# A change to a kernel

A Trainium2 kernel in raw Bass. Each change is traced through the code before it is run; then its result is given, and at the end why.

## The inputs

From the reference program:

~~~python
kernel_name = 'mk_flamingo_gated_d2_seqx_r4_70f2af'
~~~

The reference program's inputs, by name, type and shape:

~~~text
x: float32 [4, 512, 256]
ctx_1024: float32 [4, 64, 256]
mask_1x1xSxS2_ik0: int32 [1, 1, 512, 64]
g_xattn: float32 [2]
g_ffn: float32 [2]
L0_xattn_Wq: float32 [256, 256]
L0_xattn_Wk: float32 [256, 256]
L0_xattn_Wv: float32 [256, 256]
L0_xattn_Wo: float32 [256, 256]
L0_ffn_Wr: float32 [256, 8]
L0_ffn_br: float32 [8]
L0_ffn_W1: float32 [8, 256, 1024]
L0_ffn_b1: float32 [8, 1024]
L0_ffn_W2: float32 [8, 1024, 512]
L0_ffn_b2: float32 [8, 512]
L0_ffn_W3: float32 [8, 512, 256]
L0_ffn_b3: float32 [8, 256]
L1_xattn_Wq_w: float32 [256, 256]
L1_xattn_Wq_b: float32 [256]
L1_xattn_Wk_w: float32 [256, 256]
L1_xattn_Wk_b: float32 [256]
L1_xattn_Wv_w: float32 [256, 256]
L1_xattn_Wv_b: float32 [256]
L1_xattn_Wo_w: float32 [256, 256]
L1_xattn_Wo_b: float32 [256]
L1_ffn_gate_w: float32 [2, 256]
L1_ffn_w1: float32 [2, 256, 1024]
L1_ffn_b1: float32 [2, 1024]
L1_ffn_w2: float32 [2, 1024, 256]
L1_ffn_b2: float32 [2, 256]
L1_ffn_sw1: float32 [256, 1024]
L1_ffn_sb1: float32 [1024]
L1_ffn_sw2: float32 [1024, 256]
L1_ffn_sb2: float32 [256]
~~~

## The kernel

This version passes the check below. Parts that the changes do not touch are left out, as marked.

~~~python
import numpy as np
from contextlib import ExitStack
import concourse.bass as bass
from concourse import mybir
F32 = mybir.dt.float32
F32R = mybir.dt.float32r
BF16 = mybir.dt.bfloat16
I32 = mybir.dt.int32
ALU = mybir.AluOpType
ACT = mybir.ActivationFunctionType
AX = mybir.AxisListType
B, S, D = 4, 512, 256
KEYS = 64
HEADS = 16
HD = D // HEADS
P = 128
T = B * S
NT = T // P
TB = S // P
C = D // P
# ... lines 21 to 30 left out
MASKED = -1e9 * HD ** 0.5
SCALE = HD ** -0.5
# ... lines 33 to 44 left out
def normalise(nc, pool, mv, half, tmp, rstd, shift, step, count):
# ... lines 46 to 51 left out
    for _ in range(3):
        link(nc.gpsimd.tensor_tensor(tmp, rstd, rstd, ALU.mult))
        link(nc.gpsimd.tensor_tensor(tmp, tmp, half, ALU.mult))
        link(nc.gpsimd.tensor_scalar(tmp, tmp, 1.5, None, ALU.add))
        link(nc.gpsimd.tensor_tensor(rstd, tmp, rstd, ALU.mult))
    link(nc.gpsimd.tensor_tensor(shift, mv[:, :, 0], rstd, ALU.mult))
    return nc.gpsimd.tensor_scalar(shift, shift, -1.0, None, ALU.mult), count
def normalise_on_vector(nc, dve, mv, var, tmp, rstd, shift, step, q):
# ... lines 60 to 65 left out
    link(nc.vector.tensor_tensor(tmp, rstd, rstd, ALU.mult))
    link(nc.vector.tensor_tensor(tmp, tmp, var, ALU.mult))
    link(nc.vector.scalar_tensor_tensor(out=tmp, in0=tmp, scalar=-10.0 / 3.0, in1=tmp, op0=ALU.add, op1=ALU.mult))
    link(nc.vector.scalar_tensor_tensor(out=rstd, in0=tmp, scalar=5.0, in1=rstd, op0=ALU.add, op1=ALU.mult))
    link(nc.vector.scalar_tensor_tensor(out=tmp, in0=rstd, scalar=-27.0 / 1024.0, in1=rstd, op0=ALU.mult, op1=ALU.mult))
    link(nc.vector.tensor_tensor(tmp, tmp, var, ALU.mult))
    link(nc.vector.scalar_tensor_tensor(out=rstd, in0=tmp, scalar=9.0 / 16.0, in1=rstd, op0=ALU.add, op1=ALU.mult))
    return nc.vector.scalar_tensor_tensor(out=shift, in0=mv[:, :, 0], scalar=-1.0, in1=rstd, op0=ALU.mult, op1=ALU.mult)
# ... lines 74 to 89 left out
def sigmoid_attention(nc, k, io):
# ... lines 91 to 97 left out
    with ctx:
        def sb(name, shape, dt=F32):
            return ctx.enter_context(nc.sbuf_tensor(f"a_{name}", shape, dt))
# ... lines 101 to 103 left out
        w_raw, ctx_raw = k["w_raw"], k["ctx_raw"]
        later = [k[n][:].rearrange("p b c n -> p (b c n)") for n in ("kz_hi", "kz_lo")]
        w_hi, w_lo = (t[:, 0:4 * C * D].rearrange("p (w c d) -> p w c d", w=4, c=C) for t in later)
        kT = sb("kT", [P, C, B, KEYS])
        kz_hi, kz_lo = (sb(n, [P, C, B, PAIRS // C, 2, KEYS], F32R) for n in ("kz_hi", "kz_lo"))
        odd = sb("odd", [P, 2])
        vz = k["vz"]
        head = k["head"]
        ln_st, ln_mv, ln_var, ln_tmp, ln_rstd, ln_shift = head.tiles
        ln_half = sb("ln_half", [P, TB])
        last_tmp, last_step = sb("last_tmp", [P, TB]), sem("last_step")
        xq = sb("xq", [P, TB, D])
# ... lines 116 to 119 left out
        ctx_hi, ctx_lo = (sb(n, [P, C, B, 2, KEYS], F32R) for n in ("ctx_hi", "ctx_lo"))
# ... lines 121 to 131 left out
        vp_done, vz_ok, vz0, kz0 = sem("vp_done"), sem("vz_ok"), sem("vz0"), sem("kz0")
# ... lines 133 to 141 left out
        s_top, s_eq, s_tot = sb("s_top", [P, 2]), sb("s_eq", [P, 1, E0]), head.upto[:, 0:1]
        star_ok, base_ok, ex_ld, et_done, et_ok = (sem(n) for n in ("star_ok", "base_ok", "ex_ld", "et_done", "et_ok"))
        ex = xq[:, 0:HALVES, :]
        early = k["early"]
        WK, WV, WQ, WO = range(4)
        KZ = C * B * QUADS * 2 * KEYS
# ... lines 148 to 153 left out
        def _(sp):
            sp.dma_start(k["x"][:, 0:TB, :], io["x"][0]).then_inc(x_ld[0], 16)
            sp.dma_start(ctx_raw[:], io["ctx"]).then_inc(k["ctx_ld"], 16)
            sp.dma_start(w_raw[:, WK], io["wa"][0][:, WK]).then_inc(wk_ld, 16)
            sp.dma_start(w_raw[:, WV:], io["wa"][0][:, WV:]).then_inc(k["wa_ld"], 16)
# ... lines 159 to 173 left out
            sp.dma_start(w_raw[:], io["wa"][1]).then_inc(k["wa_ld"], 16)
# ... lines 175 to 179 left out
        def _(pool):
# ... lines 181 to 186 left out
            nc.gpsimd.affine_select(out=k["head_rows"][:], in_=k["head_rows"][:], compare_op=ALU.is_ge, fill=0.0,
                                    base=0, pattern=[[-HD, HPC]], channel_multiplier=1).then_inc(i_ok, 1)
            pool.wait_ge(i_ok, 5)
            nc.gpsimd.affine_select(out=k["head_rows"][:], in_=k["head_rows"][:], compare_op=ALU.is_ge, fill=0.0,
                                    base=HD - 1, pattern=[[HD, HPC]], channel_multiplier=-1).then_inc(mk_ok, 1)
# ... lines 192 to 196 left out
            def normalised(q, b, out, done, tiles=range(TB)):
                for i in tiles:
                    last = nc.gpsimd.tensor_scalar(out[:, i, :], k["x"][:, b * TB + i, :], ln_rstd[:, q, i:i + 1], ln_shift[:, q, i:i + 1],
# ... lines 200 to 209 left out
            normalised(0, 0, xq, n0_ok, range(HALF, TB))
            nc.gpsimd.memset(vz[:], 0.0).then_inc(vz0, 1)
# ... lines 212 to 222 left out
            for q in range(1, LAST):
                b, kind = NORMS[q]
                if kind == 0:
                    pool.wait_ge(mv_ok, q + 1)
                    last, steps = normalise(nc, pool, ln_mv[:, q], ln_half[:], ln_tmp[:],
                                            ln_rstd[:, q], ln_shift[:, q], ln_step, steps)
# ... lines 229 to 231 left out
                    normalised(q, b, xq, n1_ok)
# ... lines 233 to 249 left out
        def _(act):
# ... lines 251 to 274 left out
            nc.scalar.activation(ctx_hi[:], ctx_raw[:, :, :, None, :].to_broadcast([P, C, B, 2, KEYS]), ACT.Copy).then_inc(ctxh_ok, 1)
            act.wait_ge(wk_ld, 16)
            def weights_hi(w):
                nc.scalar.activation(w_hi[:, w], w_raw[:, w], ACT.Copy).then_inc(wh_ok, 1)
            def normalised(q, b, out, done):
                for i in range(HALF):
                    last = nc.scalar.activation(out[:, i, :], k["x"][:, b * TB + i, :], ACT.Identity,
                                                bias=ln_shift[:, q, i:i + 1], scale=ln_rstd[:, q, i:i + 1])
# ... lines 283 to 285 left out
            normalised(0, 0, xq, n0_ok)
# ... lines 287 to 295 left out
            nc.scalar.activation(kT[:].rearrange("p c b n -> p c (b n)"), ps[:, 4:6, 0:B * KEYS], ACT.Copy).then_inc(kT_ok, 1)
# ... lines 297 to 299 left out
            def spread(j):
                for a in range(2):
                    r = slice(2 * HD * j, 2 * HD * (j + 1))
# ... lines 303 to 342 left out
        def _(dve):
            def statistics(b, kind):
# ... lines 345 to 356 left out
                nc.vector.tensor_scalar(ln_rstd[:, q].bitcast(I32), ln_var[:].bitcast(I32), -0.5, float(RSQRT_SEED),
                                        ALU.mult, ALU.add).then_inc(mv_ok, 1)
                dve.wait_ge(mv_ok, q + 1)
                if kind or not b:
                    normalise_on_vector(nc, dve, ln_mv[:, q], ln_var[:], last_tmp[:], ln_rstd[:, q], ln_shift[:, q], last_step,
# ... lines 362 to 400 left out
            def place(b, bank):
                dve.wait_ge(r_ranked, b + 1)
                ranks = ps[:, bank, 0:TB * E0].rearrange("p (t e) -> p t e", e=E0)
                if b in (0, 2):
                    link(nc.vector.tensor_copy(head.upto[:, b // 2], ps[:, bank, TB * E0:(TB + 1) * E0]))
# ... lines 406 to 421 left out
            def weights_lo(n, w):
                dve.wait_ge(wh_ok, n + 1)
                nc.vector.tensor_tensor(w_lo[:, w], w_raw[:, w], f32(w_hi[:, w]), ALU.subtract).then_inc(wl_ok, 1)
# ... lines 425 to 429 left out
            nc.vector.tensor_tensor(ctx_lo[:].rearrange("p c b t n -> p (c b) t n"),
                                    ctx_raw[:].rearrange("p c b n -> p (c b) n")[:, :, None, :].to_broadcast([P, C * B, 2, KEYS]),
# ... lines 432 to 435 left out
            def spread_lo(j):
                for a in range(2):
                    dve.wait_ge(kzh_ok, 2 * j + a + 1)
                    r = slice(2 * HD * j, 2 * HD * (j + 1))
# ... lines 440 to 453 left out
            for b in range(B):
                dve.wait_ge(vp_done, C * (b % C + 1))
                src = ps[:, 6 + b % C, b // C * D:(b // C + 1) * D].rearrange("p (j a d) -> p j a d", a=2, d=HD)
                for a in range(2):
                    r = slice(a * KEYS, (a + 1) * KEYS)
                    last = nc.vector.tensor_copy(vz[r, b, :, a * HD:(a + 1) * HD], src[r, :, a, :])
                last.then_inc(vz_ok, 1)
# ... lines 461 to 486 left out
        def _(pe):
            def input_T(b):
# ... lines 489 to 495 left out
                for c in range(C):
                    for i in range(TB):
                        last = nc.tensor.transpose(ps[:, c, i * P:(i + 1) * P], xq[:, i, c * P:(c + 1) * P], k["ident"][:])
                last.then_inc(t1_done, 1)
            def q_proj(b):
# ... lines 501 to 505 left out
                for m in range(C):
                    for c in range(C):
                        w = slice(m * P, (m + 1) * P)
# ... lines 509 to 511 left out
            def project(b):
                pe.wait_ge(ol_ok, C * (b + 1))
                pe.wait_ge(wl_ok, 4)
                for i in range(TB):
# ... lines 516 to 519 left out
                    for c in range(C):
                        t = slice(i * P, (i + 1) * P)
# ... lines 522 to 553 left out
            def weighted(b, c):
                pe.wait_ge(p_ok, b * PAIRS + (c + 1) * QUADS)
                if b == 0:
                    pe.wait_ge(vz_ok, B)
                if b:
                    pe.wait_ge(ol_ok, C * (b - 1) + c + 1)
                for j in range(QUADS):
                    last = nc.tensor.matmul(ps[2 * HD * j:2 * HD * (j + 1), 6 + c, :], vz[:, b, c * QUADS + j, :],
# ... lines 562 to 587 left out
            for m in range(C):
                for c in range(C):
                    w = slice(m * P, (m + 1) * P)
                    last = mm3(nc, ps[:, 4 + m, 0:B * KEYS], w_hi[:, WK, c, w], w_lo[:, WK, c, w],
# ... lines 592 to 595 left out
            for b in (0, 2, 1, 3):
# ... lines 597 to 599 left out
                last.then_inc(vp_done, 1)
# ... lines 601 to 684 left out
            last = self.nc.tensor.matmul(self.bank(M1 + m), self.w2[:, m, j], self.h1[:, j], start=j == 0, stop=j == M1 - 1)
        last.then_inc(self.done, 1)
    def third_layer(self, pe, parts):
        pe.wait_ge(self.w3_ld, 16)
        for j in parts:
            pe.wait_ge(self.gelu_ok, M1 + j + 1)
            for t in range(HALVES):
                last = self.nc.tensor.matmul(self.result(t), self.h2[:, j, t * P:(t + 1) * P], self.w3[:, j],
                                             start=j == 0, stop=j == M2 - 1)
                if j == M2 - 1:
                    last.then_inc(self.y_done, 1)
    def gelu(self, act, chunks):
        for m in chunks:
            if m == 0:
                act.wait_ge(self.b_ld, 16)
            if m == M1:
                act.wait_ge(self.rows_out, 1)
            act.wait_ge(self.done, m + 1)
            self.nc.scalar.activation(self.hidden(m), self.bank(m), ACT.Gelu, bias=self.be[:, m:m + 1]).then_inc(self.gelu_ok, 1)
class Head:
    AHEAD = 2
    NORMS = 2 * B
    def __init__(self, nc, k, sb, stack):
        def sem(name):
            return stack.enter_context(nc.semaphore(f"h_{name}"))
        self.nc, self.k = nc, k
        self.xq = None
        self.st, self.mv = sb("ln_st", [P, TB, 6]), sb("ln_mv", [P, self.NORMS, TB, 2])
        self.var, self.tmp = (sb(n, [P, TB]) for n in ("ln_var", "ln_tmp"))
        self.rstd, self.shift = (sb(n, [P, self.NORMS, TB]) for n in ("ln_rstd", "ln_shift"))
        self.upto = sb("rows_upto", [P, self.AHEAD, E0])
        self.yg_ok = [sem(f"yg_ok{b}") for b in range(B)]
        self.xa_ok, self.n1_ok, self.t1_done = sem("xa_ok"), sem("n1_ok"), sem("t1_done")
        self.bn_ok, self.mv_ok, self.rs_ok, self.ln_step = (sem(n) for n in ("bn_ok", "mv_ok", "rs_ok", "ln_step"))
    @property
    def tiles(self):
        return self.st, self.mv, self.var, self.tmp, self.rstd, self.shift
    def gather(self, pool, b):
        for t in range(b * TB, (b + 1) * TB):
            pool.indirect_dma_start(out=self.k["xn"][:, t, :], out_offset=None, in_=self.k["ys0"],
                                    in_offset=bass.IndirectOffsetOnAxis(ap=self.k["back0"][:, t:t + 1], axis=0)).then_inc(self.yg_ok[b], 16)
    def add_rows(self, dve, b):
        dve.wait_ge(self.yg_ok[b], 16 * TB)
        xb = self.k["x"][:, b * TB:(b + 1) * TB, :]
        self.nc.vector.scalar_tensor_tensor(out=xb, in0=self.k["xn"][:, b * TB:(b + 1) * TB, :], scalar=self.k["tg"][:, 2:3],
                                            in1=xb, op0=ALU.mult, op1=ALU.add).then_inc(self.xa_ok, 1)
    def sums(self, dve, b, q):
        nc = self.nc
        if q == b:
            dve.wait_ge(self.xa_ok, b + 1)
        for i in range(TB):
            last = nc.vector.bn_stats(self.st[:, i, :], self.k["x"][:, b * TB + i, :])
        last.then_inc(self.bn_ok, 1)
# ... lines 738 to 741 left out
    def norm_chain(self, dve, q):
# ... lines 743 to 746 left out
        nc.vector.tensor_scalar(self.rstd[:, q].bitcast(I32), self.var[:].bitcast(I32), -0.5, float(RSQRT_SEED),
                                ALU.mult, ALU.add).then_inc(self.mv_ok, 1)
        dve.wait_ge(self.mv_ok, q + 1)
        normalise_on_vector(nc, dve, self.mv[:, q], self.var[:], self.tmp[:], self.rstd[:, q], self.shift[:, q],
                            self.ln_step, q).then_inc(self.rs_ok, 1)
        dve.wait_ge(self.rs_ok, q + 1)
    def first_norm(self, dve):
        for i in range(TB):
            last = self.nc.vector.tensor_scalar(self.xq[:, i, :], self.k["x"][:, i, :], self.rstd[:, 0, i:i + 1],
                                                self.shift[:, 0, i:i + 1], ALU.mult, ALU.add)
        last.then_inc(self.n1_ok, 1)
def softmax_attention(nc, k, io):
    NORMS = [(0, 0), (1, 0), (2, 0), (3, 0), (0, 1), (1, 1), (2, 1), (3, 1)]
    NTH = {n: i for i, n in enumerate(NORMS)}
    TICKS = NT + 2 * TB + 3
    FIRST = {NT: 0, NT + 3: 1, NT + 6: 2}
    SECOND = {NT + 1: 0, NT + 5: 1, NT + 7: 2}
    assert len(FIRST) == DRAIN_UNITS
    W1_AT = [12, 15]
    ROWS_AT = {NT - TB: 0, NT: 1, NT + 3: 2, NT + 2 * TB - 1: 3}
    LOGITS = [0, 2, 2, 2]
    ctx = ExitStack()
    with ctx:
        def sb(name, shape, dt=F32):
            return ctx.enter_context(nc.sbuf_tensor(f"s_{name}", shape, dt))
        def sem(name):
            return ctx.enter_context(nc.semaphore(f"s_{name}"))
        kz_hi, kz_lo, vz, w_raw = k["kz_hi"], k["kz_lo"], k["vz"], k["w_raw"]
        w_hi, w_lo = sb("w_hi", [P, 2, C, D], F32R), sb("w_lo", [P, 2, C, D], F32R)
        head = k["head"]
        ln_rstd, ln_shift, xq = head.rstd, head.shift, sb("xq", [P, TB, D])
        qT_hi, qT_lo = sb("qT_hi", [P, 2, C, S], F32R), sb("qT_lo", [P, 2, C, S], F32R)
        oT_hi, oT_lo = sb("oT_hi", [P, C, S], F32R), sb("oT_lo", [P, C, S], F32R)
        bq, bo = sb("bq", [P, C]), sb("bo", [P, D])
        bo_hi, bo_lo, ones_r = sb("bo_hi", [P, D], F32R), sb("bo_lo", [P, D], F32R), sb("ones_r", [P, P], F32R)
        rw, rw_hi, rw_lo = sb("rw", [P, C, E1]), sb("rw_hi", [P, C, E1], F32R), sb("rw_lo", [P, C, E1], F32R)
        mask_i, cap = sb("mask_i", [P, TB, KEYS], I32), sb("cap", [P, TB, KEYS])
        sc = sb("sc", [P, 3, HEADS, KEYS])
        top = sb("top", [P, 2, HEADS])
        pT = sb("pT", [P, PAIRS, S])
        den, rden = sb("den", [P, 2, HEADS]), sb("rden", [P, 2, HEADS])
        u32 = xq
        uh_hi, uh_lo = (t[:].rearrange("p a c s -> p (a c s)").rearrange("p (m n) -> p m n", n=SLOT) for t in (qT_hi, qT_lo))
        c_ld, cst_ok, cap_ok, bo0 = sem("c_ld"), sem("cst_ok"), sem("cap_ok"), sem("bo0")
        wh_ok, wl_ok = sem("wh_ok"), sem("wl_ok")
        yg_ok, xa_ok, n1_ok, rs_ok, t1_done = head.yg_ok, head.xa_ok, head.n1_ok, head.rs_ok, head.t1_done
        th1_ok, tl1_ok, wq_ok = (sem(n) for n in ("th1_ok", "tl1_ok", "wq_ok"))
        n2_ok, t2_done, th2_ok, tl2_ok = (sem(n) for n in ("n2_ok", "t2_done", "th2_ok", "tl2_ok"))
        q_done, qh_ok, ql_ok = sem("q_done"), sem("qh_ok"), sem("ql_ok")
        s_done, cl_ok, mx_ok, sub_ok, p_ok, den_ok, sum_ok, nm_ok = (
            sem(n) for n in ("s_done", "cl_ok", "mx_ok", "sub_ok", "p_ok", "den_ok", "sum_ok", "nm_ok"))
        pt_done, pc_ok, pv_done, oh_ok, ol_ok = (sem(n) for n in ("pt_done", "pc_ok", "pv_done", "oh_ok", "ol_ok"))
        y_done, y_used, lg_done, lg_ok = (sem(n) for n in ("y_done", "y_used", "lg_done", "lg_ok"))
        fb_ld, f1_ld, f2_ld = sem("fb_ld"), [sem(f"f1_ld{h}") for h in range(2)], [sem(f"f2_ld{h}") for h in range(2)]
        f1h_ok, f1l_ok, f2h_ok, f2l_ok = (sem(n) for n in ("f1h_ok", "f1l_ok", "f2h_ok", "f2l_ok"))
        u_hb, u_relu, u_hh, u_hl, u_y, u_used = (sem(n) for n in ("u_hb", "u_relu", "u_hh", "u_hl", "u_y", "u_used"))
        WQ, WO = range(2)
        ps = k["ps"]
        gate, gate_ok = sb("gate", [P, 2]), sem("gate_ok")
        bv, v_ld, twice_ok, vp_done, vz_ok = sb("bv", [P, D]), sem("v_ld"), sem("twice_ok"), sem("vp_done"), sem("vz_ok")
        twice = sc[:, 2].rearrange("p h n -> p (h n)").rearrange("p (c b t n) -> p c b t n", c=C, b=B, t=2)
        def value_rows(b):
            return ps[:, 4 + b % 2, b // 2 * D:(b // 2 + 1) * D]
# ... lines 810 to 813 left out
        def _(sp):
# ... lines 815 to 819 left out
            sp.dma_start(bv[:], io["bv"]).then_inc(v_ld, 16)
# ... lines 821 to 828 left out
        def _(pool):
# ... lines 830 to 836 left out
            head.gather(pool, 2)
            pool.wait_ge(yg_ok[2], 16 * TB)
            head.gather(pool, 3)
            for n in range(NT + 1):
                if n < NT:
                    pool.wait_ge(mx_ok, n + 1)
                    nc.gpsimd.tensor_tensor(sc[:, n % 3], sc[:, n % 3], top[:, n % 2, :, None].to_broadcast([P, HEADS, KEYS]),
                                            ALU.subtract).then_inc(sub_ok, 1)
                if 1 <= n < NT + 1:
                    pool.wait_ge(sum_ok, n)
                    nc.gpsimd.tensor_tensor(sc[:, (n - 1) % 3], sc[:, (n - 1) % 3],
                                            rden[:, (n - 1) % 2, :, None].to_broadcast([P, HEADS, KEYS]), ALU.mult).then_inc(nm_ok, 1)
# ... lines 849 to 857 left out
        def _(act):
            def norm(b, kind, out, done):
                q = NTH[b, kind]
                act.wait_ge(rs_ok, q + 1)
                for i in range(TB):
                    last = nc.scalar.activation(out[:, i, :], k["x"][:, b * TB + i, :], ACT.Identity,
                                                bias=ln_shift[:, q, i:i + 1], scale=ln_rstd[:, q, i:i + 1])
                last.then_inc(done, 1)
            def norm_1(b):
                if b:
                    act.wait_ge(t1_done, b)
                norm(b, 0, xq, n1_ok)
# ... lines 870 to 888 left out
            nc.scalar.activation(w_hi[:, WO], w_raw[:, 2 + WO], ACT.Copy).then_inc(wh_ok, 1)
# ... lines 890 to 930 left out
        def _(dve):
            def sums(b, kind):
                head.sums(dve, b, NTH[b, kind])
            def norm_chain(b, kind):
                head.norm_chain(dve, NTH[b, kind])
            def transposed_lo(b, th, tl):
                dve.wait_ge(th, b + 1)
                nc.vector.tensor_tensor(k["xT_lo"][:, :, b * S:(b + 1) * S], ps[:, 0:2, :],
                                        f32(k["xT_hi"][:, :, b * S:(b + 1) * S]), ALU.subtract).then_inc(tl, 1)
            def q_lo(b):
                for m in range(C):
                    dve.wait_ge(qh_ok, C * b + m + 1)
                    last = nc.vector.scalar_tensor_tensor(out=qT_lo[:, b % 2, m], in0=ps[:, 2 + m, :], scalar=bq[:, m:m + 1],
                                                          in1=f32(qT_hi[:, b % 2, m]), op0=ALU.add, op1=ALU.subtract)
                last.then_inc(ql_ok, 1)
            def bounded(n):
                dve.wait_ge(s_done, n + 1)
                if n >= 3:
                    dve.wait_ge(pt_done, n - 2)
                nc.vector.scalar_tensor_tensor(out=sc[:, n % 3], in0=ps[:, 6:8, :].rearrange("p c (h n) -> p (c h) n", h=HPC), scalar=MASKED,
                                               in1=cap[:, n % TB, None, :].to_broadcast([P, HEADS, KEYS]),
                                               op0=ALU.max, op1=ALU.min).then_inc(cl_ok, 1)
                dve.wait_ge(cl_ok, n + 1)
                if n >= 2:
                    dve.wait_ge(sub_ok, n - 1)
                nc.vector.tensor_reduce(top[:, n % 2], sc[:, n % 3], AX.X, ALU.max).then_inc(mx_ok, 1)
            def reciprocals(n):
                dve.wait_ge(p_ok, n + 1)
                if n >= 2:
                    dve.wait_ge(nm_ok, n - 1)
# ... lines 961 to 966 stand in the diff
                nc.vector.scalar_tensor_tensor(out=xb, in0=ps[:, 0:2, :].rearrange("p a (t d) -> p (a t) d", d=D), scalar=k["tg"][:, 1:2],
                                               in1=xb, op0=ALU.mult, op1=ALU.add).then_inc(y_used, 1)
                dve.wait_ge(y_used, b + 1)
            def logits(b):
                dve.wait_ge(lg_done, b + 1)
                nc.vector.tensor_copy(k["lg1"][:, b * TB:(b + 1) * TB, :],
                                      ps[:, LOGITS[b], 0:TB * E1].rearrange("p (i e) -> p i e", e=E1)).then_inc(lg_ok, 1)
            def hidden(u):
                if u:
                    dve.wait_ge(u_y, HALVES * u)
                for m in range(MH):
                    q = u * MH + m
                    dve.wait_ge(u_relu, q + 1)
                    nc.vector.tensor_copy(uh_hi[:, m], u32[:, m % TB, :]).then_inc(u_hh, 1)
                    dve.wait_ge(u_hh, q + 1)
                    nc.vector.tensor_tensor(uh_lo[:, m], u32[:, m % TB, :], f32(uh_hi[:, m]), ALU.subtract).then_inc(u_hl, 1)
            def add_shared(u):
                for t in range(HALVES):
                    dve.wait_ge(u_y, HALVES * u + t + 1)
                    x_tile = k["x"][:, u * HALVES + t, :]
                    nc.vector.scalar_tensor_tensor(out=x_tile, in0=ps[:, 4 + t, 0:D], scalar=k["tg"][:, 3:4], in1=x_tile,
                                                   op0=ALU.mult, op1=ALU.add).then_inc(u_used, 1)
            def weights_lo(w):
                nc.vector.tensor_tensor(w_lo[:, w], w_raw[:, 2 + w], f32(w_hi[:, w]), ALU.subtract).then_inc(wl_ok, 1)
# ... lines 991 to 998 stand in the diff
            nc.vector.tensor_copy(bo_hi[:], bo[:]).then_inc(cst_ok, 1)
            nc.vector.memset(cap[:, 0, :], 1.0).then_inc(cst_ok, 1)
            dve.wait_ge(cst_ok, 3)
            nc.vector.tensor_tensor(rw_lo[:], rw[:], f32(rw_hi[:]), ALU.subtract).then_inc(cst_ok, 1)
            nc.vector.tensor_tensor(bo_lo[:], bo[:], f32(bo_hi[:]), ALU.subtract).then_inc(cst_ok, 1)
            nc.vector.tensor_copy(ones_r[:].rearrange("p (a n) -> p a n", a=2), cap[:, 0:1, :].to_broadcast([P, 2, KEYS])).then_inc(cst_ok, 1)
            dve.wait_ge(cst_ok, 6)
# ... lines 1006 to 1022 stand in the diff
            head.add_rows(dve, 2)
            dve.wait_ge(cap_ok, 2)
            for n in range(TICKS):
                b, r = divmod(n, TB)
                if n < NT:
                    bounded(n)
                if 1 <= n < NT + 1:
                    reciprocals(n - 1)
                if r == 0 and b < B - 2:
                    if b:
                        head.add_rows(dve, b + 2)
                    sums(b + 2, 0)
                    norm_chain(b + 2, 0)
# ... lines 1036 to 1041 stand in the diff
                if r == 2 and 0 <= b - 2 < B:
                    norm_chain(b - 2, 1)
                if r == 2 and 0 <= b - 3 < B:
                    logits(b - 3)
                if r == 3:
                    if b + 2 < B:
                        transposed_lo(b + 2, th1_ok, tl1_ok)
                    if 0 <= b - 1 < B:
                        dve.wait_ge(oh_ok, b)
                        nc.vector.tensor_tensor(oT_lo[:], ps[:, 2:4, :], f32(oT_hi[:]), ALU.subtract).then_inc(ol_ok, 1)
                if n in ROWS_AT:
                    transposed_lo(ROWS_AT[n], th2_ok, tl2_ok)
                if n in FIRST:
                    hidden(FIRST[n])
                if n - 1 in SECOND:
                    add_shared(SECOND[n - 1])
        @block.tensor
        def _(pe):
            def input_T(b):
                pe.wait_ge(n1_ok, b + 1)
                if b:
                    pe.wait_ge(tl1_ok, b)
                for c in range(C):
                    for i in range(TB):
                        last = nc.tensor.transpose(ps[:, c, i * P:(i + 1) * P], xq[:, i, c * P:(c + 1) * P], k["ident"][:])
                last.then_inc(t1_done, 1)
            def q_proj(b):
                pe.wait_ge(tl1_ok, b + 1)
                pe.wait_ge(wl_ok, WQ + 1)
                if b:
                    pe.wait_ge(ql_ok, b)
                if b >= 3:
                    pe.wait_ge(ol_ok, b - 2)
                for m in range(C):
                    for c in range(C):
                        w = slice(m * P, (m + 1) * P)
                        last = mm3(nc, ps[:, 2 + m, :], w_hi[:, WQ, c, w], w_lo[:, WQ, c, w],
                                   k["xT_hi"][:, c, b * S:(b + 1) * S], k["xT_lo"][:, c, b * S:(b + 1) * S], c == 0, c == C - 1)
                    last.then_inc(q_done, 1)
            def scores(n):
                b, i = divmod(n, TB)
                if i == 0:
                    pe.wait_ge(ql_ok, b + 1)
                if n:
                    pe.wait_ge(cl_ok, n)
                t = slice(i * P, (i + 1) * P)
                for c in range(C):
# ... lines 1089 to 1094 stand in the diff
                pe.wait_ge(nm_ok, n + 1)
                if n:
                    pe.wait_ge(pc_ok, n)
                for j in range(PAIRS):
                    last = nc.tensor.transpose(ps[:, 4 + j // 4, (j % 4) * P:(j % 4 + 1) * P],
                                               sc[:, n % 3, 2 * j:2 * j + 2, :].rearrange("p h n -> p (h n)"), k["ident"][:])
                last.then_inc(pt_done, 1)
            def weighted(b, c):
                if c == 0:
                    pe.wait_ge(pc_ok, TB * (b + 1))
                    pe.wait_ge(ql_ok, min(b + 3, B))
                for j in range(c * PAIRS // C, (c + 1) * PAIRS // C):
                    r, c = 2 * HD * (j % 4), j // 4
                    last = nc.tensor.matmul(ps[r:r + 2 * HD, 2 + c, :], vz[:, b, j, :], pT[:, j, :], start=True, stop=True)
                if c == C - 1:
                    last.then_inc(pv_done, 1)
            def project(b):
                pe.wait_ge(ol_ok, b + 1)
                pe.wait_ge(wl_ok, WO + 1)
                for i in range(TB):
                    o, t = ps[:, i // 2, (i % 2) * D:(i % 2 + 1) * D], slice(i * P, (i + 1) * P)
                    for c in range(C):
                        mm3(nc, o, oT_hi[:, c, t], oT_lo[:, c, t], w_hi[:, WO, c, :], w_lo[:, WO, c, :], c == 0, False)
                    nc.tensor.matmul(o, ones_r[:], bo_hi[:], start=False, stop=False)
# ... lines 1119 to 1126 left out
            def logits(b):
                pe.wait_ge(tl2_ok, b + 1)
                for i in range(TB):
                    t = slice(b * S + i * P, b * S + (i + 1) * P)
# ... lines 1131 to 1134 left out
            def first_layer(u):
                pe.wait_ge(tl2_ok, u * SLOT // S + 1)
                pe.wait_ge(f1l_ok, 2)
                t = slice(u * SLOT, (u + 1) * SLOT)
                for m in range(MH):
                    q = u * MH + m
                    if q < 2:
                        pe.wait_ge(cl_ok, NT)
                    else:
                        pe.wait_ge(u_relu, q - 1)
                    w = slice(m * P, (m + 1) * P)
                    for c in range(C):
                        last = mm3(nc, ps[:, 6 + m % 2, 0:SLOT], sw1_hi(c)[:, w], sw1_lo(c)[:, w],
                                   k["xT_hi"][:, c, t], k["xT_lo"][:, c, t], c == 0, c == C - 1)
                    last.then_inc(u_hb, 1)
            def second_layer(u):
                pe.wait_ge(f2l_ok, 2)
                for t in range(HALVES):
                    if u:
                        pe.wait_ge(u_used, HALVES * (u - 1) + t + 1)
                    else:
                        pe.wait_ge(pc_ok, NT)
                    r = slice(t * P, (t + 1) * P)
                    for j in range(MH):
                        if t == 0:
                            pe.wait_ge(u_hl, u * MH + j + 1)
                        d = slice(j % 4 * D, (j % 4 + 1) * D)
# ... lines 1162 to 1173 stand in the diff
            scores(0)
            for n in range(TICKS):
                b, r = divmod(n, TB)
                if r == 2 and 0 <= b - 1 < B:
                    if b == B:
                        pe.wait_ge(lg_ok, b - 2)
                    weighted(b - 1, 0)
                    if n + 1 < NT:
                        scores(n + 1)
                    weighted(b - 1, 1)
                if 2 <= n < NT + 2:
                    probs_T(n - 2)
                if n + 1 < NT and not (r == 2 and 0 <= b - 1 < B):
                    scores(n + 1)
# ... lines 1188 to 1193 stand in the diff
                            pe.wait_ge(tl2_ok, b - 2)
                        project(b - 2)
                if r == 1 and 0 <= b - 3 < B:
                    if b == 3:
                        pe.wait_ge(y_used, b - 1)
                    logits(b - 3)
                if r == 2 and b + 2 < B:
                    if b >= 2:
                        pe.wait_ge(y_used, b - 1)
                    if b >= 3:
                        pe.wait_ge(lg_ok, b - 2)
                    input_T(b + 2)
                if r == 3 and 0 <= b - 2 < B:
                    pe.wait_ge(tl1_ok, min(b + 3, B))
                    pe.wait_ge(y_used, b - 1)
                    if b >= 3:
                        pe.wait_ge(lg_ok, b - 2)
                    rows_T(b - 2)
                if n in FIRST:
                    first_layer(FIRST[n])
                if n in SECOND:
                    second_layer(SECOND[n])
class Routing:
# ... lines 1217 to 1219 left out
def routing_steps(nc, k, L, sb, sem):
# ... lines 1221 to 1270 left out
    def on_dve(dve, between=lambda step: None):
# ... lines 1272 to 1276 left out
        def first_best(src):
            link(nc.vector.tensor_reduce(top[:], src, AX.X, ALU.max))
            link(nc.vector.tensor_tensor(eq[:], src, top[:, :, None].to_broadcast([P, NT, E]), ALU.is_ge))
# ... lines 1280 to 1329 left out
def experts_phase(nc, k, io):
# ... lines 1331 to 1333 left out
    with ctx:
        def sb(name, shape, dt=F32):
            return ctx.enter_context(nc.sbuf_tensor(f"e_{name}", shape, dt))
        def sem(name):
            k["early"].spent.append(nc.alloc_semaphore(name=f"e_{name}"))
            return k["early"].spent[-1]
        early = k["early"]
        w1_raw, w2_raw, w3_raw = early.w1, early.w2, early.w3
        head = k["head"]
        w1_hi, w1_lo = (sb(n, [P, M1, C, P], F32R) for n in ("w1_hi", "w1_lo"))
        w3_hi, w3_lo = (sb(n, [P, M2, D], F32R) for n in ("w3_hi", "w3_lo"))
        w2_hi, w2_lo = (k[n][:].rearrange("p b c n -> p (b c n)").rearrange("p (m j n) -> p m j n", m=M2, j=M1) for n in ("kz_hi", "kz_lo"))
        W1Q = 4
        Q1 = M1 // W1Q
        W2_AT = (5,M1-1,M1,M1+1)
        W2_LOW_AT = {M1 - 1: (0, 1), M1: (2,), M1 + 1: (3,)}
        W3_AT = M1 + 2
        FINISH_AT = M1+1
        RING = len(HIDDEN_BANKS)
        w2_ld = [sem(f"w2_ld{h}") for h in range(2)]
        b3e = sb("b3e", [P, D])
        b3_ld, zero_ok, w1q_ok, fw_st = sem("b3_ld"), sem("zero_ok"), sem("w1q_ok"), sem("fw_st")
        warm = sb("warm", [P, 2])
        be, be_next = sb("be", [P, BL]), sb("be_next", [P, BL])
        be_ok = sem("be_ok")
        xg = sb("xg", [P, HALVES, D])
        gT_hi, gT_lo = sb("gT_hi", [P, C, SLOT], F32R), sb("gT_lo", [P, C, SLOT], F32R)
        h32 = sb("h32", [P, RING, SLOT])
        h_hi, h_lo = sb("h_hi", [P, BL, SLOT], F32R), sb("h_lo", [P, BL, SLOT], F32R)
        head.xq = h32[:]
        yo = k["xn"][:, 0:HALVES]
        b_ld, w1_ld, w3_ld, xg_ld = (sem(n) for n in ("b_ld", "w1_ld", "w3_ld", "xg_ld"))
        y_st = k["y0_st"]
        w1h_ok, w1l_ok, w2h_ok, w2l_ok, w3h_ok, w3l_ok = (sem(n) for n in ("w1h_ok", "w1l_ok", "w2h_ok", "w2l_ok", "w3h_ok", "w3l_ok"))
        gt_done, gh_ok, gl_ok, hb_done = (sem(n) for n in ("gt_done", "gh_ok", "gl_ok", "hb_done"))
        gelu_ok, hh_ok, hl_ok, y_done, y_used = (sem(n) for n in ("gelu_ok", "hh_ok", "hl_ok", "y_done", "y_used"))
        ps, meta, xs, ys = k["ps"], k["meta0"], k["xs0"], k["ys0"]
        LAST, UNITS, BLOCKS = B - 1, T // SLOT, T // P
        r_top, r_posf = sb("r_top", [P, TB]), sb("r_posf", [P, TB])
        r_eq, r_place = sb("r_eq", [P, TB, E0]), sb("r_place", [P, TB, E0])
        r_oh = sb("r_oh", [P, TB, E0], BF16)
        step, over = sb("r_step", [P, BLOCKS]), sb("r_over", [P, E0, BLOCKS])
        slots, some, ends, seen, ones, word = (sb(n, [P, w]) for n, w in (
            ("r_slots", E0), ("r_some", E0), ("r_ends", E0 + 1), ("r_prior", E0 + 1), ("r_ones", E0), ("r_word", E0)))
        spare, count = sb("r_spare", [P, E0]), sb("r_count", [P, SLOTS0 + 1])
        past, rowf = sb("r_past", [P, SLOTS0 + 1, E0]), sb("r_rowf", [P, SLOTS0 + 1])
        rows = sb("r_rows", [1, SLOTS0 + 1], I32)
        skip, visit, visit_ok = sb("r_skip", [P, SLOTS0 + 1, E0]), sb("r_visit", [1, SLOTS0 + 1], I32), sem("visit_ok")
        rest, full, origin = sb("r_rest", [P, E0]), sb("r_full", [P, E0]), sb("r_start", [P, 2])
        counted, early_at, early_ok = sb("r_counted", [P, SLOTS0 + 1]), sb("r_early", [1, 1], I32), sem("early_ok")
        bounds, posy = sb("r_bounds", [P, E0]), sb("r_posy", [P, NT])
        after, gone = sb("r_after", [P, NT, E0]), sb("r_gone", [P, NT])
        consts, r_link, r_oh_ok, r_ranked, r_pos_ok, meta_ok, rows_ok = (
            sem(n) for n in ("consts", "r_link", "r_oh_ok", "r_ranked", "r_pos_ok", "meta_ok", "rows_ok"))
        CONSTS = BLOCKS + SLOTS0 + 1 + E0 + 9
        blocks, half, first, upto, word_u = (sb(n, [P, w]) for n, w in (
            ("r_blocks", E0), ("r_half", E0), ("r_first", E0 + 1), ("r_upto", E0 + 1), ("r_wordu", E0)))
# ... lines 1391 to 1410 left out
        def of_head(t, h):
            return t[:, :, :, h * KEYS:(h + 1) * KEYS].rearrange("p b c n -> p (b c) n")
        def by_head(t):
            return t.rearrange("p (m n) -> p m n", n=KEYS)
# ... lines 1415 to 1429 left out
        def _(sp):
            sp.wait_ge(meta_ok, 4)
            sp.wait_ge(early.done, M1)
            with sp.Fori(0, E0) as e:
                n0, n1, v = slots_of(nc, sp, meta, e, SLOTS0)
                with sp.If(n0 < n1):
# ... lines 1436 to 1441 left out
                    for h in range(2):
                        sp.wait_ge(w2l_ok, v * M2 + (h + 1) * M2 // 2)
                        cols = slice(h * M2 // 2, (h + 1) * M2 // 2)
# ... lines 1445 to 1466 left out
            with sp.Fori(0, units) as u:
# ... lines 1468 to 1474 left out
                for a in range(2):
                    sp.wait_ge(uhb_done, u * BL + M1 + (a + 1) * M2 // 2)
                    cols = slice(a * M2 // 2, (a + 1) * M2 // 2)
# ... lines 1478 to 1484 left out
        def _(pool):
# ... lines 1486 to 1550 left out
            for b in range(Head.AHEAD):
# ... lines 1552 to 1554 left out
                head.gather(pool, b)
        @block.scalar
        def _(act):
            def slot(s, v=None):
                for m in range(BL):
                    act.wait_ge(hb_done, s * BL + m + 2)
                    act.wait_ge(hl_ok, s * BL + m + 1)
                    nc.scalar.activation(h32[:, m % RING], ps[:, HIDDEN_BANKS[m % RING], 0:SLOT], ACT.Gelu,
# ... lines 1563 to 1579 left out
            def first_weights(v):
                act.wait_ge(w1_ld, 16 * v + 16)
                for h in range(1, W1Q):
                    w = slice(h * Q1, (h + 1) * Q1)
# ... lines 1584 to 1633 left out
        def _(dve):
# ... lines 1635 to 1644 left out
            def slot(s, v, first):
                for m in range(BL):
                    n = s * BL + m
                    dve.wait_ge(gelu_ok, n + 1 + RING)
                    nc.vector.tensor_copy(h_hi[:, m], h32[:, m % RING]).then_inc(hh_ok, 1)
                    dve.wait_ge(hh_ok, n + 1)
                    nc.vector.tensor_tensor(h_lo[:, m], h32[:, m % RING], f32(h_hi[:, m]), ALU.subtract).then_inc(hl_ok, 1)
# ... lines 1652 to 1737 left out
            def first_weights(v):
                dve.wait_ge(w1_ld, 16 * v + 16)
                nc.vector.tensor_copy(w1_hi[:, 0:Q1], w1_raw[:, 0:Q1]).then_inc(w1q_ok, 1)
                for h in range(W1Q):
# ... lines 1742 to 1745 left out
                    w = slice(h * Q1, (h + 1) * Q1)
# ... lines 1747 to 1770 left out
            link(nc.vector.tensor_tensor(need[:], head.upto[:], early.gap[:, None, :].to_broadcast([P, Head.AHEAD, E0]), ALU.add))
# ... lines 1772 to 1779 left out
            for m in range(C):
                last = nc.vector.tensor_scalar(kT.rearrange("p (b c n) -> p b c n", b=B, c=C)[:, :, m, :],
                                               ps[:, UNIT_BANK, m * B * KEYS:(m + 1) * B * KEYS].rearrange("p (b n) -> p b n", b=B),
# ... lines 1783 to 1792 left out
            head.add_rows(dve, 0)
            head.sums(dve, 0, 0)
            head.norm_chain(dve, 0)
            head.first_norm(dve)
            head.add_rows(dve, 1)
            head.sums(dve, 1, 1)
            head.norm_chain(dve, 1)
        @block.tensor
        def _(pe):
# ... lines 1802 to 1808 left out
            def slot(s, v):
# ... lines 1810 to 1836 left out
                for j in range(M2):
                    pe.wait_ge(hl_ok, s * BL + M1 + j + 1 + RING)
                    for t in range(HALVES):
                        r = slice(t * P, (t + 1) * P)
# ... lines 1841 to 1874 left out
            for m in range(C):
                for c in range(C):
                    last = nc.tensor.matmul(ps[:, UNIT_BANK, m * B * KEYS:(m + 1) * B * KEYS], k["w_raw"][:, 0, c, m * P:(m + 1) * P],
                                            k["ctx_raw"][:, c].rearrange("p b n -> p (b n)"), start=c == 0, stop=c == C - 1)
# ... lines 1879 to 1906 left out
            pe.wait_ge(head.n1_ok, 1)
            pe.wait_ge(ug_ok, units + 1)
            for c in range(C):
                if c == UNIT_BANK:
                    pe.wait_ge(uy_used, units + 1)
                for i in range(TB):
                    last = nc.tensor.transpose(ps[:, c, i * P:(i + 1) * P], head.xq[:, i, c * P:(c + 1) * P], k["ident"][:])
            last.then_inc(head.t1_done, 1)
def last_ffn_phase(nc, k, io, out):
# ... lines 1916 to 1919 left out
    with ctx:
        def sb(name, shape, dt=F32):
            return ctx.enter_context(nc.sbuf_tensor(f"f_{name}", shape, dt))
# ... lines 1923 to 1941 left out
        def w2(f, j):
            cols = slice(j % 4 * D, (j % 4 + 1) * D)
            return second_hi[f][j // 4][:, cols], second_lo[f][j // 4][:, cols]
        b1, b2 = k["fb1"], k["w_raw"][:, 0:2].rearrange("p w c d -> p (w c) d")[:, 0:FF]
        rb = sb("rb", [P, E1 * MH])
        rb_hi, rb_lo = sb("rb_hi", [P, MH, P], F32R), sb("rb_lo", [P, MH, P], F32R)
        row = k["ctx_raw"][:].rearrange("p c b n -> p (c b n)").rearrange("p (e d) -> p e d", e=E1)
        gT_hi, gT_lo = sb("gT_hi", [P, C, SLOT], F32R), sb("gT_lo", [P, C, SLOT], F32R)
        RING = len(HIDDEN_BANKS)
        h32 = k["vz"][:].rearrange("p b j d -> p b (j d)")
# ... lines 1952 to 2006 left out
        def _(act):
# ... lines 2008 to 2011 left out
            def hidden(q, f, between=lambda m: None):
                for m in range(MH):
                    act.wait_ge(hb_done, q * MH + m + 1)
                    act.wait_ge(hl_ok, q * MH + m + 1)
                    nc.scalar.activation(h32[:, m % RING], ps[:, HIDDEN_BANKS[m % RING], 0:SLOT], ACT.Relu,
# ... lines 2017 to 2037 left out
        def _(dve):
# ... lines 2039 to 2051 left out
            def hidden(q, between=lambda m: None):
                for m in range(MH):
                    n = q * MH + m
                    dve.wait_ge(relu_ok, n + 1 + RING)
                    nc.vector.tensor_copy(h_hi[:, m], h32[:, m % RING]).then_inc(hh_ok, 1)
                    dve.wait_ge(hh_ok, n + 1)
                    nc.vector.tensor_tensor(h_lo[:, m], h32[:, m % RING], f32(h_hi[:, m]), ALU.subtract).then_inc(hl_ok, 1)
# ... lines 2059 to 2116 left out
        def _(pe):
# ... lines 2118 to 2124 left out
            def unit(q, f, xh, xl, between=lambda: None):
                for m in range(MH):
                    pe.wait_ge(relu_ok, q * MH + m + 1)
                    w = slice(m * P, (m + 1) * P)
# ... lines 2129 to 2132 left out
                for t in range(HALVES):
                    pe.wait_ge(y_used, HALVES * q + t + 1)
                    r = slice(t * P, (t + 1) * P)
# ... lines 2136 to 2166 left out
def build(nc, io, out):
    ctx = ExitStack()
    with ctx:
        def sb(name, shape, dt=F32):
            return ctx.enter_context(nc.sbuf_tensor(name, shape, dt))
        k = {
# ... lines 2173 to 2179 left out
            "w_raw": sb("w_raw", [P, 4, C, D]), "ctx_raw": sb("ctx_raw", [P, C, B, KEYS]),
# ... lines 2181 to 2195 left out
        k["vz"] = sb("vz", [P, B, PAIRS, 2 * HD])
        k["kz_hi"], k["kz_lo"] = (sb(n, [P, B, C, HPC * KEYS], F32R) for n in ("kz_hi", "kz_lo"))
        mid = ctx.enter_context(ExitStack())
        k["head"] = Head(nc, k, sb, mid)
# ... lines 2200 to 2219 left out
def kernel(**inputs):
# ... lines 2221 to 2235 left out
    arrays = {
        "x": a["x"].reshape(T, D),
        "ctx": split_rows(np.ascontiguousarray(a["ctx_1024"].reshape(B * KEYS, D).T)).reshape(P, C, B, KEYS),
# ... lines 2239 to 2241 left out
        "mask": np.ascontiguousarray(np.swapaxes(a["mask_1x1xSxS2_ik0"].reshape(TB, P, KEYS), 0, 1)),
# ... lines 2243 to 2245 left out
        "bv": a["L1_xattn_Wv_b"].reshape(1, D), "bo": a["L1_xattn_Wo_b"].reshape(1, D),
# ... lines 2247 to 2261 left out
    for n in ("g", "br", "bv", "b3", "fb2"):
# ... lines 2263 to 2266 left out
~~~

## The check

Each version is built for the chip and then run in the instruction-level simulator with its race detector on. The run must end, and the outputs must be finite and agree with the reference within bounds. A version can fail by a data race, a semaphore race, a deadlock, NaN or inf, wrong values, a read of memory that it has not written, or a refusal by the build. The simulator fills memory that was never written with NaN and refuses most reads of bytes that still belong to an earlier tile. The race detector takes semaphore waits and drains, with what follows from them, as order. Queue order serves between TensorE's matmuls and transposes, except in the row-tile case below; on another engine it does not order a compute instruction's write after an earlier compute instruction's read, whatever the distance. It also counts as data races, when nothing orders them, two engines on one PSUM bank and 32-partition quadrant, reads included; two matmuls from different row tiles of one tiling mode into one bank and quadrant; and two Pool instructions in which different Q7 cores both read or both write the same 16 partitions, the cores being counted from each operand's start partition. A wait on an engine's compute instruction covers its earlier compute instructions. Most reads of SBUF or PSUM bytes last written under another tensor's name are refused, padding included.

## Change 1, to the kernel above

~~~diff
--- before.py
+++ after.py
@@ -961,6 +961,16 @@
                 nc.vector.tensor_reduce(den[:, n % 2], sc[:, n % 3], AX.X, ALU.add).then_inc(den_ok, 1)
                 dve.wait_ge(den_ok, n + 1)
                 nc.vector.reciprocal(rden[:, n % 2], den[:, n % 2]).then_inc(sum_ok, 1)
+            def values():
+                dve.wait_ge(v_ld, 16)
+                dve.wait_ge(vp_done, B)
+                for b in range(B):
+                    src = value_rows(b).rearrange("p (j a d) -> p j a d", a=2, d=HD)
+                    for a in range(2):
+                        r = slice(a * KEYS, (a + 1) * KEYS)
+                        last = nc.vector.tensor_tensor(k["vz"][r, b, :, a * HD:(a + 1) * HD], src[r, :, a, :],
+                                                       bv[r, :].rearrange("p (j a d) -> p j a d", a=2, d=HD)[:, :, a, :], ALU.add)
+                last.then_inc(vz_ok, 1)
             def residual(b):
                 dve.wait_ge(y_done, b + 1)
                 xb = k["x"][:, b * TB:(b + 1) * TB, :]
@@ -991,8 +1001,6 @@
             nc.vector.tensor_copy(w_hi[:, WQ], w_raw[:, 2 + WQ]).then_inc(wq_ok, 1)
             dve.wait_ge(wq_ok, 1)
             weights_lo(WQ)
-            nc.vector.tensor_copy(twice.rearrange("p c b t n -> p (c b) t n"), k["ctx_raw"][:].rearrange("p c b n -> p (c b) n")[:, :, None, :]
-                                  .to_broadcast([P, C * B, 2, KEYS])).then_inc(twice_ok, 1)
             transposed_lo(0, th1_ok, tl1_ok)
             dve.wait_ge(c_ld, CLD)
             nc.vector.tensor_copy(rw_hi[:], rw[:]).then_inc(cst_ok, 1)
@@ -1006,17 +1014,10 @@
             nc.vector.tensor_scalar(cap[:], mask_i[:], 0.0, HUGE - MASKED, ALU.not_equal, ALU.mult).then_inc(cap_ok, 1)
             dve.wait_ge(cap_ok, 1)
             nc.vector.tensor_scalar(cap[:], cap[:], MASKED, None, ALU.add).then_inc(cap_ok, 1)
+            nc.vector.tensor_copy(twice.rearrange("p c b t n -> p (c b) t n"), k["ctx_raw"][:].rearrange("p c b n -> p (c b) n")[:, :, None, :]
+                                  .to_broadcast([P, C * B, 2, KEYS])).then_inc(twice_ok, 1)
             dve.wait_ge(wh_ok, 1)
             weights_lo(WO)
-            dve.wait_ge(v_ld, 16)
-            dve.wait_ge(vp_done, B)
-            for b in range(B):
-                src = value_rows(b).rearrange("p (j a d) -> p j a d", a=2, d=HD)
-                for a in range(2):
-                    r = slice(a * KEYS, (a + 1) * KEYS)
-                    last = nc.vector.tensor_tensor(k["vz"][r, b, :, a * HD:(a + 1) * HD], src[r, :, a, :],
-                                                   bv[r, :].rearrange("p (j a d) -> p j a d", a=2, d=HD)[:, :, a, :], ALU.add)
-            last.then_inc(vz_ok, 1)
             dve.wait_ge(fb_ld, 32)
             q_lo(0)
             transposed_lo(1, th1_ok, tl1_ok)
@@ -1036,6 +1037,8 @@
                 if r == 1:
                     if b + 1 < B:
                         q_lo(b + 1)
+                    if b == 0:
+                        values()
                     if 0 <= b - 2 < B:
                         residual(b - 2)
                         sums(b - 2, 1)
@@ -1089,6 +1092,13 @@
                     last = mm3(nc, ps[:, 6 + c, :], qT_hi[:, b % 2, c, t], qT_lo[:, b % 2, c, t],
                                kz_hi[:, b, c, :], kz_lo[:, b, c, :], True, True)
                 last.then_inc(s_done, 1)
+            def values():
+                pe.wait_ge(twice_ok, 1)
+                for b in range(B):
+                    for c in range(C):
+                        last = nc.tensor.matmul(value_rows(b), twice[:, c, b].rearrange("p t n -> p (t n)"),
+                                                w_raw[:, 1, c, :], start=c == 0, stop=c == C - 1)
+                    last.then_inc(vp_done, 1)
             def probs_T(n):
                 if n == 0:
                     pe.wait_ge(vz_ok, 1)
@@ -1162,12 +1172,6 @@
                         last = mm3(nc, ps[:, 4 + t, 0:D], uh_hi[:, j, r], uh_lo[:, j, r],
                                    sw2_hi(j // 4)[:, d], sw2_lo(j // 4)[:, d], j == 0, j == MH - 1)
                     last.then_inc(u_y, 1)
-            pe.wait_ge(twice_ok, 1)
-            for b in range(B):
-                for c in range(C):
-                    last = nc.tensor.matmul(value_rows(b), twice[:, c, b].rearrange("p t n -> p (t n)"),
-                                            w_raw[:, 1, c, :], start=c == 0, stop=c == C - 1)
-                last.then_inc(vp_done, 1)
             q_proj(0)
             input_T(1)
             pe.wait_ge(cst_ok, 6)
@@ -1188,6 +1192,8 @@
                 if r == 0:
                     if b + 1 < B:
                         q_proj(b + 1)
+                    if b == 0:
+                        values()
                     if 0 <= b - 2 < B:
                         pe.wait_ge(tl1_ok, min(b + 2, B))
                         if b >= 3:
~~~

### Trace

1. The hunks, in order.
   - DVE `values()` is defined: it reads PSUM banks 4 and 5 and `bv`, writes `k["vz"]`, waits `v_ld` and `vp_done`, and increments `vz_ok`.
   - The DVE copy into `twice` (alias of `sc[:, 2]`, read from `ctx_raw`, `twice_ok`) leaves its place after `weights_lo(WQ)`.
   - The copy is put after the second `cap` op, and the inline value block leaves its place before `dve.wait_ge(fb_ld, 32)`.
   - DVE calls `values()` in tick 1 after `q_lo(1)`.
   - PE `values()` is defined: it reads `twice` and `w_raw[:, 1]`, writes banks 4 and 5, and increments `vp_done` four times.
   - The inline PE value matmuls leave the place before `q_proj(0)`.
   - PE calls `values()` in tick 0 after `q_proj(1)`.

2. Does `twice` in `sc[:, 2]` survive until PE reads it? The sc slots are n % 3. Tick 0 uses slot 0 and tick 1 uses slot 1; slot 2 is first written by `bounded(2)`, after `dve.wait_ge(s_done, n + 1)` = 3. PE issues `scores(2)` in tick 1, after `values()` in tick 0. The Trainium skill states that matmuls start and complete in program order, so s_done 3 covers the eight value matmuls. Those waited `twice_ok` 1, so the DVE copy is ordered before the overwrite as well. Pool reaches slot 2 only at mx_ok 3. Closed.

3. Are banks 4 and 5 free in between? `value_rows(b)` gives bank 4 columns 0:256 (b=0), bank 5 0:256 (b=1), bank 4 256:512 (b=2) and bank 5 256:512 (b=3). Each group closes before the next opens, so a later start flag in the same bank does no harm to finished data. Scores use banks 6 and 7, q_proj banks 2 and 3, input_T banks 0 and 1. DVE reads only after `dve.wait_ge(vp_done, B)` = 4, when PE is finished there. The next PE writer is `probs_T(0)` in tick 2, which has `pe.wait_ge(vz_ok, 1)`. Closed by that line.

4. Are the operands legal? The DVE add has one PSUM input and one SBUF input, both from partition 0 or 64, and is unchanged in form. `bv` is guarded by `v_ld` 16. `k["vz"]` is first read by `weighted(0, 0)` at tick 6, long after `vz_ok`. `twice` is written under `sc` and read under `sc`. Nothing fails here.

5. The loop's own waits, by hand. Before the loop PE runs `q_proj(0)`, `input_T(1)`, `wait cst_ok 6`, `scores(0)`. DVE runs `q_lo(0)` and `transposed_lo(1, ...)`, then `add_rows(2)`.
   - Tick 0, PE: `scores(1)` has `pe.wait_ge(cl_ok, n)` = 1, given by DVE `bounded(0)`; `q_proj(1)` needs tl1_ok 2 and ql_ok 1; then `values()`.
   - Tick 1, DVE: `bounded(1)` (s_done 2), `reciprocals(0)`, `q_lo(1)` (qh_ok 4, after `q_proj(1)`), `values()` (vp_done 4, already issued by PE).
   - Tick 1, PE: `scores(2)` with cl_ok 2, from `bounded(1)`.
   - Tick 2, PE: `probs_T(0)` with nm_ok 1 and vz_ok 1, both from tick-1 work.
   The printed in-loop waits have no cycle. The middle and last ticks contain no new instruction.

6. What else depended on the old time of vp_done? The value matmuls were the last printed use in this phase of `w_raw[:, 1]`. In `last_ffn_phase`, `b1, b2 = k["fb1"], k["w_raw"][:, 0:2].rearrange("p w c d -> p (w c) d")[:, 0:FF]` places a bias table over the first two weight planes. `row` views 512 words of `ctx_raw` as (E1, D) with D = 256, so E1 is 2. Taking `w` from 0:2 gives four rows of D; a table of two rows would have needed only plane 0, so row 2, which is `w_raw[:, 1, 0]`, is very probably covered.

7. When is that table loaded? The softmax phase owns `fb_ld`, and DVE waits `dve.wait_ge(fb_ld, 32)`, that is, two DMAs. The names `fb1` and `fb2` (the latter in `for n in ("g", "br", "bv", "b3", "fb2"):`) fit those two. No printed DVE instruction of this phase reads either table, so the wait looks like a hand-over to the next phase. The issuing SP lines are left out, so destination and guard are an inference.

8. Consequence if one of the two DMAs fills `w_raw[:, 0:2]`. In the passing version it must be ordered after PE has read `w_raw[:, 1]`, or it would be a race there. Its guard must also be met before DVE passes `fb_ld`, hence before `q_lo(0)`. The old order supplied exactly this: PE ran values first, vp_done reached 4, and the DVE value block stood just above the fb_ld wait. The natural guard is `vp_done` at B, or `vz_ok`.

9. Follow that guard through the new order.
   - SP: the bias DMA waits for vp_done 4.
   - PE: `values()` follows `scores(1)`, which waits cl_ok 1.
   - DVE: cl_ok 1 comes from `bounded(0)` in tick 0, behind `dve.wait_ge(fb_ld, 32)`, which the diff leaves before the loop.
   - So DVE waits SP, SP waits PE, PE waits DVE. PE is also held earlier, at `scores(0)`, since `ql_ok` 1 comes from `q_lo(0)` behind the same wait.
   A `vz_ok` guard closes the same cycle, with DVE `values()` in tick 1.

10. Could the guard be another signal? If it were q_done or t1_done from `q_proj(0)` or `input_T(1)`, the DMA would now write `w_raw[:, 1]` before PE `values()` reads it. If the table is loaded only in the last phase, nothing fails. The `ctx_raw` read by the moved copy still precedes the fb_ld wait and signals `twice_ok`, so the fb_ld wait does not hold up a load guarded by that semaphore.

11. Weighing. All printed PSUM, `sc` and in-loop orders close. The weak place is the fb_ld wait left ahead of the loop while the last read of `w_raw[:, 1]` moved into it. `b2` over `w_raw[:, 0:2]`, two fb DMAs and a DVE wait with no printed DVE reader of `fb1` or `fb2` point to a load guarded by the value matmuls. The forecast is a deadlock at `dve.wait_ge(fb_ld, 32)`; second a race on `w_raw`; third a pass, should the left-out SP lines load elsewhere.

Verdict before the run: it deadlocks (chance of passing: 29 in 100).

### Result

The version passed the check. It also gave the right result on a Trainium2 chip.

## Why change 1 passed

A near version failed with a data race:

~~~text
RaceCondition: Single-core race (core 0)
WRITE(w_raw) without proper synchronization with prior op READ(w_raw) which is PE instruction #1991, but this WRITE is only synchronized with PE instructions through #1984.
Prior Instruction I-4696 :  PE Matmult out=[dt.float32@psum_set+2816:[[4096, 128], [1, 256]]] in=[dt.float32@w_raw_set+512:[[2048, 128], [1, 256]], dt.float32@s_sc_set+2432:[[3072, 128], [1, 128]]] start_tensor_calc=True stop_tensor_calc=False tile_size=(128, 128) tile_position=(0, 0) 
[cut]
~~~

From that version to this one:

~~~diff
--- before.py
+++ after.py
@@ -709,5 +709,5 @@
             return stack.enter_context(nc.semaphore(f"h_{name}"))
         self.nc, self.k = nc, k
-        self.xq = k["w_raw"][:, 0:2].rearrange("p w c d -> p (w c) d")
+        self.xq = None
         self.st, self.mv = sb("ln_st", [P, TB, 6]), sb("ln_mv", [P, self.NORMS, TB, 2])
         self.var, self.tmp = (sb(n, [P, TB]) for n in ("ln_var", "ln_tmp"))
@@ -775,5 +775,5 @@
         w_hi, w_lo = sb("w_hi", [P, 2, C, D], F32R), sb("w_lo", [P, 2, C, D], F32R)
         head = k["head"]
-        ln_rstd, ln_shift, xq = head.rstd, head.shift, head.xq
+        ln_rstd, ln_shift, xq = head.rstd, head.shift, sb("xq", [P, TB, D])
         qT_hi, qT_lo = sb("qT_hi", [P, 2, C, S], F32R), sb("qT_lo", [P, 2, C, S], F32R)
         oT_hi, oT_lo = sb("oT_hi", [P, C, S], F32R), sb("oT_lo", [P, C, S], F32R)
@@ -1367,4 +1367,5 @@
         h32 = sb("h32", [P, RING, SLOT])
         h_hi, h_lo = sb("h_hi", [P, BL, SLOT], F32R), sb("h_lo", [P, BL, SLOT], F32R)
+        head.xq = h32[:]
         yo = k["xn"][:, 0:HALVES]
         b_ld, w1_ld, w3_ld, xg_ld = (sem(n) for n in ("b_ld", "w1_ld", "w3_ld", "xg_ld"))
~~~

The riskiest read is PE's late one of `w_raw[:, 1, c, :]`, now in tick 0 after `q_proj(1)`. It is safe from the normalised rows because `xq` is a tensor of its own: `sb("xq", [P, TB, D])`, with the earlier `head.xq = h32[:]` in the experts phase.

In the near version `self.xq = k["w_raw"][:, 0:2]...` made `xq` cover planes 0 and 1. The named Matmult reads `w_raw_set+512`, plane 1 (each plane is 512 words), and writes `psum_set+2816`, bank 5 columns 256:512. Its other operand is 384 words into `sc` slot 2, so it is the b = 3, c = 0 matmul of `values()`. The writer is cut off; likely it is ACT's `norm(b, 0, xq, n1_ok)` for b = 2. Its printed guard `act.wait_ge(t1_done, b)` is met by `input_T(1)`, issued before `values()`, so it cannot cover #1991.

The deciding rule comes from the message: a write must be synchronised with the prior read. The three changed lines remove the shared bytes. The other moved orders hold too: `scores(2)` follows the value matmuls on PE before `bounded(2)` overwrites `sc[:, 2]`, and `probs_T(0)` waits `vz_ok`.

The trace in hindsight. Steps 7 to 9 went wrong. From `dve.wait_ge(fb_ld, 32)` and the later phase's `b2` view they inferred a softmax-phase load into `w_raw`, then assumed a `vp_done` or `vz_ok` guard for it. The pass shows that no such cycle exists; no printed line gives that destination or guard. Step 10 named the harmless alternative, a load only in the last phase, but the verdict ranked it third. On the printed lines, steps 2 to 5 had closed every order they examined.

No step visited the buffer that mattered. Step 6 saw that a late read of `w_raw[:, 1]` is exposed to a new writer, yet did not list the softmax phase's aliases. The printed `xq = sb("xq", [P, TB, D])` shows that `norm_1` does not touch `w_raw`, and `u32 = xq` inherits that. The race ranked second, on `w_raw`, is absent from this version; it did occur in the near version, with those planes aliased as `xq`, rather than through the bias load that step 10 imagined.

To carry over. When a read is moved later, list every tensor that shares its bytes and check that each next writer's wait covers the moved read. Do not build a deadlock from a guard that no printed line shows.
